# A change to a kernel

A Trainium2 kernel in raw Bass. Each change is traced through the code before it is run; then its result is given, and at the end why.

## The inputs

From the reference program:

~~~python
kernel_name = 'mk_flamingo_gated_d4_seqx_r8_5a6b1c'
~~~

The reference program's inputs, by name, type and shape:

~~~text
x: float32 [8, 56, 256]
ctx_2048: float32 [8, 1500, 256]
mask_BxS2_ik0: int32 [8, 1500]
mask_BxS2_bf1: bool [8, 1500]
g_xattn: float32 [4]
g_ffn: float32 [4]
L0_xattn_Wq: float32 [256, 256]
L0_xattn_bq: float32 [256]
L0_xattn_Wk: float32 [256, 256]
L0_xattn_bk: float32 [256]
L0_xattn_Wv: float32 [256, 256]
L0_xattn_bv: float32 [256]
L0_xattn_Wo: float32 [256, 256]
L0_xattn_bo: float32 [256]
L0_xattn_ln_gamma: float32 [256]
L0_xattn_ln_beta: float32 [256]
L0_xattn_residual_scale: float32 []
L0_ffn_w_gate_router: float32 [8, 256]
L0_ffn_w_gate_proj: float32 [8, 96, 256]
L0_ffn_w_up_proj: float32 [8, 96, 256]
L0_ffn_w_down_proj: float32 [8, 256, 96]
L1_xattn_Wq: float32 [256, 256]
L1_xattn_Wk: float32 [256, 64]
L1_xattn_Wv: float32 [256, 64]
L1_xattn_Wo: float32 [256, 256]
L1_ffn_gate_w: float32 [32, 256]
L1_ffn_Wg: float32 [32, 96, 256]
L1_ffn_Wu: float32 [32, 96, 256]
L1_ffn_Wd: float32 [32, 256, 96]
L2_xattn_Wq: float32 [256, 256]
L2_xattn_Wg: float32 [256, 256]
L2_xattn_bg: float32 [256]
L2_xattn_Wkv: float32 [512, 256]
L2_xattn_Wo: float32 [256, 256]
L2_ffn_W_router: float32 [256, 8]
L2_ffn_We_gate: float32 [8, 256, 176]
L2_ffn_We_up: float32 [8, 256, 176]
L2_ffn_We_down: float32 [8, 176, 256]
L2_ffn_Ws_gate: float32 [256, 352]
L2_ffn_Ws_up: float32 [256, 352]
L2_ffn_Ws_down: float32 [352, 256]
L3_xattn_Wq: float32 [256, 256]
L3_xattn_bq: float32 [256]
L3_xattn_Wkv: float32 [256, 512]
L3_xattn_bkv: float32 [512]
L3_xattn_Wp: float32 [256, 256]
L3_xattn_bp: float32 [256]
L3_ffn_wa: float32 [256, 16]
L3_ffn_rg: float32 [16, 256, 128]
L3_ffn_rgb: float32 [16, 128]
L3_ffn_rw1: float32 [16, 256, 128]
L3_ffn_rb1: float32 [16, 128]
L3_ffn_rw2: float32 [16, 128, 256]
L3_ffn_rb2: float32 [16, 256]
L3_ffn_sg: float32 [2, 256, 128]
L3_ffn_sgb: float32 [2, 128]
L3_ffn_sw1: float32 [2, 256, 128]
L3_ffn_sb1: float32 [2, 128]
L3_ffn_sw2: float32 [2, 128, 256]
L3_ffn_sb2: float32 [2, 256]
~~~

## The kernel

This version passes the check below. Parts that the changes do not touch are left out, as marked.

~~~python
import math
import numpy as np
import concourse.bass as bass
from concourse import mybir
from contextlib import ExitStack
FP32 = mybir.dt.float32
BF16 = mybir.dt.bfloat16
U32 = mybir.dt.uint32
I32 = mybir.dt.int32
U8 = mybir.dt.uint8
ALU = mybir.AluOpType
ACT = mybir.ActivationFunctionType
X_AXIS = mybir.AxisListType.X
XY_AXES = mybir.AxisListType.XY
B, S, D = 8, 56, 256
N_TOK = B * S
TT, NT = 112, 4
T = 1500
# ... lines 19 to 26 left out
class Stage:
# ... lines 28 to 33 left out
    def sem(self, name):
        self.semaphores.append(self.stack.enter_context(self.nc.semaphore(f"{self.name}_{name}")))
        return self.semaphores[-1]
    def sems(self, name, n):
        return [self.sem(f"{name}{k}") for k in range(n)]
# ... lines 39 to 59 left out
def in_order(engine, sem, start=0):
    count = [start]
    def link(instruction):
        count[0] += 1
        instruction.then_inc(sem, 1)
        engine.wait_ge(sem, count[0])
        return count[0]
    return link
# ... lines 68 to 92 left out
def norm_stage(P, k):
    nc = P.nc
    with Stage(nc, f"norm{k}") as st:
# ... lines 96 to 102 left out
        xn_ready, turned_done = st.sem("xn_ready"), st.sems("turned_done", KT)
        block = st.block()
        @block.vector
        def _(dve):
            link = in_order(dve, dve_step)
# ... lines 108 to 132 left out
def ffn_stage(P, k, E, n, F, routing, weight_e, biased=False):
    nc, dram = P.nc, P.dram
    with Stage(nc, f"ffn{k}") as st:
# ... lines 136 to 163 left out
        w_loaded, act_ready, gate_done = st.sems("w_loaded", 2), st.sems("act_ready", 2), st.sems("gate_done", 2)
        up_done, h_ready = st.sems("up_done", 2), st.sems("h_ready", 2)
        down_done, acc_done = st.sems("down_done", 2), st.sems("acc_done", 2)
# ... lines 167 to 221 left out
        def _(act):
# ... lines 223 to 225 left out
            elif routing == "sigmoid":
# ... lines 227 to 240 left out
        def _(dve):
            link = in_order(dve, dve_step)
# ... lines 243 to 253 left out
            else:
# ... lines 255 to 270 left out
                elif routing == "sigmoid":
# ... lines 272 to 330 left out
def xattn0_stage(P):
    nc, dram = P.nc, P.dram
    HH = 8
    with Stage(nc, "xa0") as st:
# ... lines 335 to 337 left out
        mask_i = st.sb("mask_i", [KP, B * KN], I32)
        keep = st.sb("keep", [KP, B * KN])
# ... lines 340 to 343 left out
        ctxT = [st.sb(f"ctxT{s}", [128, KT, T]) for s in range(2)]
        kT = [st.sb(f"kT{s}", [128, 2, T]) for s in range(2)]
# ... lines 346 to 351 left out
        num, den, rden, unit = (st.sb(n, [128, S]) for n in ("num", "den", "rden", "unit"))
# ... lines 353 to 359 left out
        loaded, ctx_loaded = st.sem("loaded"), st.sems("ctx_loaded", 2)
        q_done, q_ready = st.sem("q_done"), st.sem("q_ready")
        proj_done, proj_free = st.sems("proj_done", 2), st.sems("proj_free", 2)
        qblk_ready, att_done = st.sems("qblk_ready", 2), st.sems("att_done", 2)
        score_done, clip_done = st.sems("score_done", 3), st.sems("clip_done", 3)
        exp_done, pv_done, acc_done = st.sems("exp_done", 3), st.sems("pv_done", 3), st.sems("acc_done", 3)
        den_done, taken = st.sem("den_done"), st.sems("taken", 2)
        dve_step, scale_ready = st.sem("dve_step"), st.sems("scale_ready", 2)
# ... lines 368 to 376 left out
        def _(sp):
# ... lines 378 to 382 left out
            with sp.Fori(0, B // 2) as i:
# ... lines 384 to 388 left out
        def _(pe):
# ... lines 390 to 396 left out
            with pe.Fori(0, B // 2) as i:
                for s in range(2):
# ... lines 399 to 414 left out
                    def weigh(m):
# ... lines 416 to 431 left out
                    for m in range(M):
# ... lines 433 to 437 left out
                        if m >= 2:
                            weigh(m - 2)
                        if m == KN + 4:
                            total(0)
                    weigh(M - 2)
                    weigh(M - 1)
                    total(1)
            pe.wait_ge(taken[1], B + 1)
# ... lines 446 to 451 left out
        def _(pool):
            nc.gpsimd.memset(zeros[:], 0.0).then_inc(zeros_ready, 1)
            pool.wait_ge(zeros_ready, 1)
            with pool.Fori(0, B // 2) as i:
# ... lines 456 to 478 left out
        def _(act):
# ... lines 480 to 483 left out
            with act.Fori(0, B // 2) as i:
# ... lines 485 to 504 left out
        def _(dve):
            link = in_order(dve, dve_step)
# ... lines 507 to 509 left out
            with dve.Fori(0, B // 2) as i:
                for s in range(2):
# ... lines 512 to 520 left out
                    def take(h):
# ... lines 522 to 534 left out
                        done(nc.vector.tensor_reduce(den[:], den_m[:].rearrange("p a q -> p q a"), X_AXIS, ALU.add))
                        done(nc.vector.tensor_reduce(num[:], num_m[:].rearrange("p a q -> p q a"), X_AXIS, ALU.add))
                        done(nc.vector.reciprocal(rden[:], den[:]))
                        done(nc.vector.tensor_tensor(unit[:], den[:], rden[:], ALU.mult))
# ... lines 539 to 550 left out
            link = in_order(dve, dve_step, 2 + 9 * 2 * B)
# ... lines 552 to 568 left out
def xattn1_stage(P):
    nc, dram = P.nc, P.dram
    G, HG, GD = 4, 4, 64
    R, NR = 128, 7
    KA = GD + 3
    with Stage(nc, "xa1") as st:
# ... lines 575 to 579 left out
        ctxT = [st.sb(f"ctxT{s}", [128, KT, T]) for s in range(2)]
        kA = [st.sb(f"kA{s}", [KA, T]) for s in range(2)]
        v = [st.sb(f"v{s}", [KP, KN, GD]) for s in range(2)]
        qA = [st.sb(f"qA{s}", [KA, G, HG, S]) for s in range(2)]
        keep = [st.sb(f"keep{s}", [GD + 1, T], U8) for s in range(2)]
        probs = [st.sb(f"probs{r}", [R, T]) for r in range(2)]
        probsT = [st.sb(f"probsT{r}", [KP, KN, R]) for r in range(2)]
        negmax, den, rden = st.sb("negmax", [R, NR]), st.sb("den", [R, NR]), st.sb("rden", [R, NR])
        num_m = st.sb("num_m", [GD, G, HG, S])
        score_ps = st.ps("score", [128, 3, 512])
        turn_ps = [st.ps(f"turn{r}", [128, 512]) for r in range(2)]
        pv_ps = st.ps("pv", [GD, 1024])
        proj_ps = st.ps("proj", [128, 512])
        loaded, ctx_loaded, keep_loaded = st.sem("loaded"), st.sems("ctx_loaded", 2), st.sems("keep_loaded", 2)
        q_done, q_ready = st.sem("q_done"), st.sem("q_ready")
        proj_done, proj_free = st.sem("proj_done"), st.sem("proj_free")
        qA_ready, mask_ready, pv_done = st.sems("qA_ready", 2), st.sems("mask_ready", 2), st.sems("pv_done", 2)
        score_done, max_done, exp_done, norm_done = (st.sem("score_done"), st.sem("max_done"), st.sem("exp_done"),
                                                     st.sem("norm_done"))
        turn_done, turn_free = st.sems("turn_done", 2), st.sems("turn_free", 2)
# ... lines 600 to 607 left out
        def _(sp):
# ... lines 609 to 615 left out
            with sp.Fori(0, B // 2) as i:
# ... lines 617 to 622 left out
        def _(pe):
# ... lines 624 to 632 left out
            with pe.Fori(0, B // 2) as i:
# ... lines 634 to 685 left out
            pe.wait_ge(taken, B + 1)
# ... lines 687 to 692 left out
        def _(pool):
            with pool.Fori(0, B // 2) as i:
# ... lines 695 to 703 left out
        def _(act):
# ... lines 705 to 707 left out
            with act.Fori(0, B // 2) as i:
                for s in range(2):
# ... lines 710 to 723 left out
                    for r in range(NR):
                        act.wait_ge(max_done, NR * b + r + 1)
                        nc.scalar.activation(probs[r % 2][:], score_ps[:, :, 0:KC], ACT.Exp, bias=negmax[:, r:r + 1],
                                             accum_out=den[:, r:r + 1]).then_inc(exp_done, 1)
# ... lines 728 to 731 left out
        def _(dve):
# ... lines 733 to 740 left out
            with dve.Fori(0, B // 2) as i:
                for s in range(2):
# ... lines 743 to 747 left out
                    for r in range(NR):
# ... lines 749 to 755 left out
                        nc.vector.reciprocal(rden[:, r:r + 1], den[:, r:r + 1]).then_inc(dve_step, 1)
# ... lines 757 to 772 left out
def xattn2_stage(P):
    nc, dram = P.nc, P.dram
    with Stage(nc, "xa2") as st:
# ... lines 776 to 781 left out
        ctxT = [st.sb(f"ctxT{s}", [128, KT, T]) for s in range(2)]
# ... lines 783 to 791 left out
        loaded, ctx_loaded = st.sem("loaded"), st.sems("ctx_loaded", 2)
        q_done, q_low, q_exp, gate_done, gate_ready = (st.sem("q_done"), st.sem("q_low"), st.sem("q_exp"),
                                                       st.sem("gate_done"), st.sem("gate_ready"))
        kv_done, low_done, relu_done, exp_done = (st.sems(n, RING) for n in ("kv_done", "low_done", "relu_done", "exp_done"))
        fk_done, used = st.sems("fk_done", RING), st.sems("used", RING)
        v_done = st.sems("v_done", RING)
        sum_done, sum_read, out_done, out_read = st.sems("sum_done", 2), st.sem("sum_read"), st.sem("out_done"), st.sem("out_read")
# ... lines 799 to 804 left out
        def _(sp):
# ... lines 806 to 809 left out
            with sp.Fori(0, B // 2) as i:
# ... lines 811 to 815 left out
        def _(pe):
# ... lines 817 to 825 left out
            with pe.Fori(0, B // 2) as i:
# ... lines 827 to 860 left out
            pe.wait_ge(out_read, B + 1)
# ... lines 862 to 867 left out
        def _(act):
# ... lines 869 to 875 left out
            with act.Fori(0, B // 2) as i:
# ... lines 877 to 886 left out
        def _(dve):
# ... lines 888 to 898 left out
            with dve.Fori(0, B // 2) as i:
# ... lines 900 to 937 left out
def xattn3_stage(P):
    nc = P.nc
    P.kT_dram = nc.dram_tensor("k_parts", (3, D, B, T), BF16).ap()
    P.qT_dram = nc.dram_tensor("q_parts", (3, D, N_TOK), BF16).ap()
    with Stage(nc, "xa3") as keep:
        values = keep.sb("values", [128, B * KN * D])
        P.v32 = values[0:KP].rearrange("p (n d) -> p n d", d=D)
        halves = values[0:KP].bitcast(BF16).rearrange("p (a n) -> p a n", a=4)
        P.v8 = values[0:KP].bitcast(BF16)[:, 0:B * KN * D].rearrange("p (n d) -> p n d", d=D)
# ... lines 947 to 955 left out
def xattn3_keys(P):
    nc, dram = P.nc, P.dram
    KE = KP + 1
    with Stage(nc, "xa3k") as st:
        wkv, bkv = st.sb("wkv", [128, KT, 2 * D]), st.sb("bkv", [128, 2 * D])
        ident16 = st.sb("ident16", [128, 128], BF16)
        ctxT = [st.sb(f"ctxT{s}", [128, KT, T]) for s in range(2)]
# ... lines 963 to 967 left out
        turned = [st.sb(f"turned{h}", [128, T], BF16) for h in range(2)]
# ... lines 969 to 971 left out
        turn_ps = [st.ps(f"turn{h}", [128, 2, 1024], BF16) for h in range(2)]
        loaded, ctx_loaded, ident_ready = st.sem("loaded"), st.sems("ctx_loaded", 2), st.sem("ident_ready")
        kv_done, kv_read = st.sems("kv_done", RING), st.sems("kv_read", RING)
        dve_step, ints_ready, khat_done = st.sem("dve_step"), st.sem("ints_ready"), st.sem("khat_done")
        part_done, rest_done = st.sems("part_done", 3), st.sems("rest_done", 2)
        turn_done, copied, stored = st.sems("turn_done", 2), st.sems("copied", 2), st.sems("stored", 2)
# ... lines 978 to 983 left out
        def steps(engine, batch):
            with engine.Fori(0, B // 2 - 1) as i:
                for s in range(2):
                    batch(2 * i + s, s, 2)
            batch(B - 2, 0, 1)
            batch(B - 1, 1, 0)
        @block.sync
        def _(sp):
# ... lines 992 to 1003 left out
            with sp.Fori(0, B // 2 - 1) as i:
# ... lines 1005 to 1008 left out
            for b in range(B - 2, B):
                store(b)
            for h in range(2):
                sp.wait_ge(stored[h], 16 * 3 * B + 1)
        @block.tensor
        def _(pe):
# ... lines 1015 to 1022 left out
            def turn(b, x):
# ... lines 1024 to 1030 left out
            def batch(b, s, more):
                turns = {5: 0, 9: 1, 11: 2}
                for n in range(KN):
                    if n + RING < KN:
                        if more:
                            project(b + 1, 1 - s, n + RING)
                    elif more == 2:
                        project(b + 2, s, n + RING - KN)
                    if n in turns:
                        turn(b, turns[n])
# ... lines 1041 to 1048 left out
        def _(pool):
# ... lines 1050 to 1052 left out
            def batch(b, s, more):
                pool.wait_ge(part_done[1], b + 1)
                nc.gpsimd.tensor_tensor(kb[s][:], kb[s][:], part[1][:], ALU.subtract).then_inc(rest_done[1], 1)
                if more:
                    khat(b + 1, 1 - s)
            khat(0, 0)
            steps(pool, batch)
        @block.scalar
        def _(act):
            def batch(b, s, more):
                for x, source in enumerate((khat_done, rest_done[0], rest_done[1])):
                    act.wait_ge(source, b + 1)
                    nc.scalar.activation(part[x][:], kb[s][:], ACT.Copy).then_inc(part_done[x], 1)
                    for h in range(2):
                        act.wait_ge(turn_done[h], 3 * b + x + 1)
                        act.wait_ge(stored[h], 16 * (3 * b + x) + 1)
                        nc.scalar.activation(turned[h][:].rearrange("p (a n t) -> p a n t", a=2, n=6),
                                             turn_ps[h][:, :, 0:6 * KE].rearrange("p a (n t) -> p a n t", t=KE)[:, :, :, 0:KP], ACT.Copy)\
                            .then_inc(copied[h], 1)
            steps(act, batch)
        @block.vector
        def _(dve):
            def read(b, s, n):
                dve.wait_ge(kv_done[n % RING], RU * b + n // RING + 1)
                nc.vector.tensor_tensor(kb[s][:, n, :], kv_ps[n % RING][0:KP, 0:D], bkv[0:KP, 0:D], ALU.add)
                nc.vector.tensor_tensor(P.v32[:, bass.ds(b * KN + n, 1), :].rearrange("p o d -> p (o d)"),
                                        kv_ps[n % RING][0:KP, D:2 * D], bkv[0:KP, D:2 * D], ALU.add)\
                    .then_inc(kv_read[n % RING], 1)
            def quantise(b, s, after_another):
                dve.wait_ge(kv_read[RING - 1], RU * b + RU + 1)
                count = [0]
                def done(ins):
                    count[0] += 1
                    ins.then_inc(dve_step, 1)
                    dve.wait_ge(dve_step, 6 * b + count[0] + 1)
                done(nc.vector.tensor_reduce(scale[s][:].rearrange("p n h -> p (n h)"), by_head(kb[s][:]), X_AXIS, ALU.max,
                                             apply_absolute_value=True))
                done(nc.vector.tensor_scalar(scale[s][:], scale[s][:], 1.0 / 127.0, 1e-8, ALU.mult, ALU.max))
                done(nc.vector.reciprocal(inv[s][:], scale[s][:]))
                if after_another:
                    dve.wait_ge(khat_done, b)
                done(nc.vector.tensor_tensor(by_head(ints[:]), by_head(kb[s][:]), wide(inv[s][:]), ALU.mult))
                nc.vector.tensor_scalar(ints[:], ints[:], ROUND, -ROUND, ALU.add, ALU.add).then_inc(ints_ready, 1)
                largest(b, done)
            def largest(b, done):
                done(nc.vector.tensor_reduce(vmax_b[:], P.v32[:, bass.ds(b * KN, KN), :].rearrange("p n d -> p d n"), X_AXIS, ALU.max,
                                             apply_absolute_value=True))
                done(nc.vector.tensor_tensor(P.vmax[:], P.vmax[:], vmax_b[:], ALU.max))
            def batch(b, s, more):
                if more:
                    dve.wait_ge(part_done[2], b + 1)
                for n in range(KN):
                    if more:
                        read(b + 1, 1 - s, n)
                    if n == 7:
                        dve.wait_ge(part_done[0], b + 1)
                        nc.vector.tensor_tensor(kb[s][:], kb[s][:], part[0][:], ALU.subtract).then_inc(rest_done[0], 1)
                if more:
                    quantise(b + 1, 1 - s, True)
            dve.wait_ge(loaded, 32)
            nc.vector.tensor_copy(ident16[:], P.ident[:]).then_inc(ident_ready, 1)
            nc.vector.memset(P.vmax[:], 0.0).then_inc(dve_step, 1)
            for n in range(KN):
                read(0, 0, n)
            quantise(0, 0, False)
            steps(dve, batch)
def xattn3_values_queries(P):
    nc, dram = P.nc, P.dram
    with Stage(nc, "xa3q") as st:
        wq, bq = st.sb("wq", [128, KT, D]), st.sb("bq", [128, D])
        vscaled = [st.sb(f"vscaled{r}", [KP, KN, D]) for r in range(2)]
        vinv, vdiag = st.sb("vinv", [128, 2]), st.sb("vdiag", [128, 2, 128])
        vinv_row = st.sb("vinv_row", [KP, D])
        q, qi, = st.sb("q", [TT, NT, D]), st.sb("qi", [TT, NT, D])
        scale, inv = st.sb("scale", [TT, NT, H]), st.sb("inv", [TT, NT, H])
        part = [st.sb(f"part{x}", [TT, NT, D], BF16) for x in range(3)]
        ident16 = st.sb("ident16", [128, 128], BF16)
        partT = st.sb("partT", [128, 3, 2, N_TOK], BF16)
        q_ps = st.ps("q_ps", [128, NT, D])
        vt_ps, row_ps = st.ps("vt", [128, 512]), st.ps("row", [128, 512])
        turn_ps = [st.ps(f"turn{r}", [128, 1024], BF16) for r in range(2)]
        loaded, q_done, vt_done = st.sem("loaded"), st.sem("q_done"), st.sem("vt_done")
# ... lines 1135 to 1141 stand in the diff
                if b > first:
                    engine.wait_ge(rounded_v[r], b - first)
                engine.tensor_tensor(vscaled[r][:], P.v32[:, b * KN:(b + 1) * KN, :],
                                     vinv_row[:].unsqueeze(1).broadcast_to([KP, KN, D]), ALU.mult).then_inc(scaled_v[r], 1)
                engine.wait_ge(scaled_v[r], b - first + 1)
                if r:
                    engine.wait_ge(scaled_v[0], b // 2 + 1)
                engine.tensor_scalar(P.v8[:, b * KN:(b + 1) * KN, :], vscaled[r][:], ROUND, -ROUND, ALU.add, ALU.add).then_inc(rounded_v[r], 1)
        @block.sync
        def _(sp):
            sp.dma_start(wq[:], dram["x3_wq"].rearrange("(c p) n -> p c n", p=128)).then_inc(loaded, 16)
            sp.dma_start(bq[:], dram["x3_bq"]).then_inc(loaded, 16)
            for x in range(3):
                sp.wait_ge(copied, 2 * x + 2)
                sp.dma_start(P.qT_dram[x].rearrange("(h p) t -> p h t", p=128), partT[:, x]).then_inc(stored, 16)
            sp.wait_ge(stored, 48)
        @block.tensor
        def _(pe):
            load_wait(pe, loaded, 2)
            for j in range(NT):
                for c in range(KT):
                    last = nc.tensor.matmul(q_ps[0:TT, j, :], P.xnT[:, c, j * TT:(j + 1) * TT], wq[:, c, :],
                                            start=(c == 0), stop=(c == KT - 1))
            last.then_inc(q_done, 1)
            pe.wait_ge(parts_done, 1)
            for x in range(3):
                for h in range(2):
                    k = 2 * x + h
                    if k >= 2:
                        pe.wait_ge(copied, k - 1)
                    for j in range(NT):
                        last = nc.tensor.transpose(turn_ps[k % 2][:, j * TT:(j + 1) * TT], part[x][:, j, h * 128:(h + 1) * 128],
                                                   ident16[0:TT, 0:TT])
                    last.then_inc(turn_done, 1)
            for h in range(2):
                last = nc.tensor.transpose(vt_ps[:, h * KP:(h + 1) * KP], P.vmax[:, h * 128:(h + 1) * 128], P.ident[0:KP, 0:KP])
            last.then_inc(vt_done, 1)
            pe.wait_ge(diag_done, 1)
            for h in range(2):
                last = nc.tensor.matmul(row_ps[0:KP, h * 128:(h + 1) * 128], P.ones[:, 0:KP], vdiag[:, h, :], start=True, stop=True)
            last.then_inc(row_done, 1)
        @block.scalar
        def _(act):
            for k in range(6):
                act.wait_ge(turn_done, k + 1)
                nc.scalar.activation(partT[:, k // 2, k % 2, :], turn_ps[k % 2][:, 0:N_TOK], ACT.Copy).then_inc(copied, 1)
        @block.vector
        def _(dve):
            link = in_order(dve, dve_step)
            load_wait(dve, loaded, 2)
            nc.vector.tensor_copy(ident16[:], P.ident[:])
            dve.wait_ge(q_done, 1)
            link(nc.vector.tensor_tensor(q[:], q_ps[0:TT], bq[0:TT, :].unsqueeze(1).broadcast_to([TT, NT, D]), ALU.add))
            link(nc.vector.tensor_scalar(q[:], q[:], 0.25, None, ALU.mult))
            def groups(t):
                return t.rearrange("p j (h e) -> p (j h) e", e=HD)
            def wide(t):
                return t.rearrange("p j h -> p (j h)").unsqueeze(2).broadcast_to([TT, NT * H, HD])
            link(nc.vector.tensor_reduce(scale[:].rearrange("p j h -> p (j h)"), groups(q[:]), X_AXIS, ALU.max, apply_absolute_value=True))
            link(nc.vector.tensor_scalar(scale[:], scale[:], 1.0 / 127.0, 1e-8, ALU.mult, ALU.max))
            link(nc.vector.reciprocal(inv[:], scale[:]))
            link(nc.vector.tensor_tensor(groups(qi[:]), groups(q[:]), wide(inv[:]), ALU.mult))
            link(nc.vector.tensor_scalar(qi[:], qi[:], ROUND, -ROUND, ALU.add, ALU.add))
            link(nc.vector.tensor_tensor(groups(q[:]), groups(qi[:]), wide(scale[:]), ALU.mult))
            for x in range(2):
                link(nc.vector.tensor_copy(part[x][:], q[:]))
                link(nc.vector.tensor_tensor(q[:], q[:], part[x][:], ALU.subtract))
            nc.vector.tensor_copy(part[2][:], q[:]).then_inc(parts_done, 1)
            dve.wait_ge(vt_done, 1)
            link(nc.vector.tensor_reduce(P.v_scale[:], vt_ps[:, 0:2 * KP].rearrange("p (h t) -> p h t", h=2), X_AXIS, ALU.max))
            link(nc.vector.tensor_scalar(P.v_scale[:], P.v_scale[:], 1.0 / 127.0, 1e-8, ALU.mult, ALU.max))
            link(nc.vector.reciprocal(vinv[:], P.v_scale[:]))
            for h in range(2):
                last = nc.vector.tensor_scalar(vdiag[:, h, :], P.ident[:], vinv[:, h:h + 1], None, ALU.mult)
            last.then_inc(diag_done, 1)
            dve.wait_ge(row_done, 1)
            nc.vector.tensor_copy(vinv_row[:], row_ps[0:KP, 0:D]).then_inc(inv_ready, 1)
            dve.wait_ge(inv_ready, 1)
            quantise(nc.vector, 0, 0, VB)
        @block.gpsimd
        def _(pool):
            pool.wait_ge(inv_ready, 1)
            quantise(nc.gpsimd, 1, VB, B)
def attend_order(*streams):
    return [(name, k) for _, name, k in sorted((first + k * step, name, k) for name, count, first, step in streams for k in range(count))]
def xattn3_attend(P):
    nc, dram = P.nc, P.dram
    NK = B * KN
    CHUNK = 2 * KC
    NC = B * T // CHUNK
    NA = NT * NC
    NG = NK // 3
    PER_A, PER_G = NA // 2, NG // 2
    QUARTERS = 4
# ... lines 1236 to 1246 stand in the diff
        qB = [st.sb(f"qB{s}", [128, N_TOK], BF16) for s in range(2)]
        vpad = P.vpad
        zeros, ones16 = st.sb("zeros", [KP, N_TOK], BF16), st.sb("ones16", [KP, HD], BF16)
        ident16 = st.sb("ident16", [128, 128], BF16)
        e = [st.sb(f"e{r}", [KP, 3, N_TOK]) for r in range(2)]
        r8 = [st.sb(f"r8{r}", [KP, 3, N_TOK], BF16) for r in range(2)]
        negmax, esum = ([st.sb(f"{n}{s}", [TT, NT, NC]) for s in range(2)] for n in ("negmax", "esum"))
        diff, corr = st.sb("diff", [TT, NT, NC]), st.sb("corr", [TT, NT, NC])
        negm, m_rest = st.sb("negm", [TT, NT]), st.sb("m_rest", [TT, NT])
        m_parts = st.sb("m_parts", [TT, NT, MROWS], BF16)
        den, rden_h = st.sb("den", [TT, NT]), st.sb("rden_h", [TT, NT])
        ln255 = st.sb("ln255", [128, 1])
        first_ps = [st.ps(f"first{p}", [128, 2, 512]) for p in range(2)]
# ... lines 1260 to 1266 stand in the diff
        keys_scored, keys_exp = st.sem("keys_scored"), st.sem("keys_exp")
        split_done, mT_done, m_ready = st.sem("split_done"), st.sem("mT_done"), st.sem("m_ready")
        diff_done, corr_done = st.sem("diff_done"), st.sem("corr_done")
        round_done, pv_done = st.sems("round_done", 2), st.sems("pv_done", 2)
        dve_step, half_done, half_read = st.sem("dve_step"), st.sem("half_done"), st.sem("half_read")
        pool_step = st.sem("pool_step")
        st.start_at_one(first_summed, keys_exp, round_done, pv_done)
        block = st.block()
        @block.sync
        def _(sp):
            def load_queries(t, loaded, row):
                for g in range(6):
                    sp.dma_start(t[g * HD:(g + 1) * HD, :], P.qT_dram[Q_PART[g], bass.ds(row, HD), :]).then_inc(loaded, 16)
            def load_keys(s, quarter, row):
                b0, nb = quarter * B // QUARTERS, B // QUARTERS
                for g in range(6):
                    sp.dma_start(kS[s][g * HD:(g + 1) * HD, b0 * T:(b0 + nb) * T].rearrange("p (b t) -> p b t", b=nb),
                                 P.kT_dram[K_PART[g], bass.ds(row, HD), b0:b0 + nb, :]).then_inc(k_loaded[s][quarter], 16)
            for s in range(2):
                load_queries(qA[s], qA_loaded[s], s * HD)
                for quarter in range(QUARTERS):
                    load_keys(s, quarter, s * HD)
                load_queries(qB[s], qB_loaded[s], s * HD)
            with sp.Fori(0, H // 2 - 1) as i:
                for s in range(2):
                    h = 2 * i + s
                    sp.wait_ge(first_scored[1], PER_A * h + PER_A)
                    load_queries(qA[s], qA_loaded[s], (h + 2) * HD)
                    for quarter in range(QUARTERS):
                        sp.wait_ge(keys_scored, NG * h + GQ * (quarter + 1))
                        load_keys(s, quarter, (h + 2) * HD)
                    load_queries(qB[s], qB_loaded[s], (h + 2) * HD)
        @block.gpsimd
# ... lines 1300 to 1305 stand in the diff
            for s in range(2):
                nc.gpsimd.tensor_tensor(vpad[s][:, :, s * HD:(s + 1) * HD], P.v8[:, :, s * HD:(s + 1) * HD], ones_wide, ALU.mult)\
                    .then_inc(vpad_ready[s], 1)
            with pool.Fori(0, H // 2 - 1) as i:
                for s in range(2):
                    h = 2 * i + s
                    pool.wait_ge(pv_done[1], PER_G * h + PER_G + 1)
                    nc.gpsimd.tensor_tensor(vpad[s][:, :, bass.ds(i % 4 * (2 * HD) + s * HD, HD)], P.v8[:, :, 0:HD], P.v8[:, :, 0:HD],
                                            ALU.subtract).then_inc(pool_step, 1)
                    pool.wait_ge(pool_step, 3 + h + 1)
                    nc.gpsimd.tensor_tensor(vpad[s][:, :, bass.ds((i + 1) % 4 * (2 * HD) + s * HD, HD)], P.v8[:, :, bass.ds((h + 2) * HD, HD)],
                                            ones_wide, ALU.mult).then_inc(vpad_ready[s], 1)
        @block.tensor
        def _(pe):
            def first(h, s, hs, a):
                p, c, j = a % 2, a // NT, a % NT
                if a == 0:
                    pe.wait_ge(qA_loaded[s], 96 * hs + 96)
                if a % (NA // QUARTERS) == 0:
                    pe.wait_ge(k_loaded[s][a // (NA // QUARTERS)], 96 * hs + 96)
                pe.wait_ge(first_summed[p], PER_A * h + a // 2 + 1)
                for k in range(2):
                    t0 = c * CHUNK + k * KC
                    last = nc.tensor.matmul(first_ps[p][0:TT, k, 0:KC], qA[s][:, j * TT:(j + 1) * TT],
                                            kS[s][:, t0:t0 + KC], start=True, stop=True)
                last.then_inc(first_scored[p], 1)
            def turn(h):
                pe.wait_ge(split_done, h + 1)
                pe.wait_ge(keys_exp, NG * h + 1)
                for j in range(NT):
                    last = nc.tensor.transpose(mT_ps[:, j * TT:(j + 1) * TT], m_parts[:, j, :], ident16[0:TT, 0:TT])
                last.then_inc(mT_done, 1)
            def keys(h, s, hs, g):
                if g == 0:
                    pe.wait_ge(m_ready, h + 1)
                    pe.wait_ge(qB_loaded[s], 96 * hs + 96)
                pe.wait_ge(keys_exp, NG * h + g + 1)
                for k in range(3):
                    t0 = (3 * g + k) * KP
                    last = nc.tensor.matmul(keys_ps[0:KP, k, 0:N_TOK], kS[s][:, t0:t0 + KP], qB[s][:], start=True, stop=True)
                last.then_inc(keys_scored, 1)
            def weigh(h, s, hs, g):
                if g == 0:
                    pe.wait_ge(vpad_ready[s], hs + 1)
                pe.wait_ge(round_done[g % 2], PER_G * h + g // 2 + 2)
                for k in range(3):
                    last = nc.tensor.matmul(out_ps[:, 0:N_TOK], vpad[s][:, 3 * g + k, :], r8[g % 2][:, k, :],
                                            start=False, stop=False, skip_group_check=True)
                last.then_inc(pv_done[g % 2], 1)
            def head(i, s, more=2):
# ... lines 1356 to 1365 stand in the diff
                        keys(h, s, i, k + 2)
                    elif what == "keys" and more:
                        keys(*following, k + 2 - NG)
# ... lines 1369 to 1382 stand in the diff
                nc.tensor.matmul(out_ps[:, 0:N_TOK], zeros[:, 0:128], zeros[:], start=True, stop=False, skip_group_check=True)
                with pe.Fori(4 * half, 4 + 3 * half) as i:
                    for s in range(2):
                        head(i, s)
                if half:
                    head(H // 2 - 1, 0, more=1)
                    head(H // 2 - 1, 1, more=0)
                nc.tensor.matmul(out_ps[:, 0:N_TOK], zeros[:, 0:128], zeros[:], start=False, stop=True, skip_group_check=True)\
                    .then_inc(half_done, 1)
        @block.scalar
        def _(act):
            def first(h, s, a):
                p, c, j = a % 2, a // NT, a % NT
                act.wait_ge(max_done, NA * h + a + 1)
                nc.scalar.activation(first_ps[p][0:TT, :, 0:KC], first_ps[p][0:TT, :, 0:KC], ACT.Exp,
                                     bias=negmax[s][:, j, c:c + 1], accum_out=esum[s][:, j, c:c + 1]).then_inc(first_summed[p], 1)
            def rows(h, s):
                act.wait_ge(mT_done, h + 1)
                nc.scalar.activation(qB[s][QROWS:QROWS + MROWS, :], mT_ps[:, 0:N_TOK], ACT.Copy).then_inc(m_ready, 1)
            def correction(h):
                act.wait_ge(diff_done, h + 1)
                nc.scalar.activation(corr[:], diff[:], ACT.Exp).then_inc(corr_done, 1)
            def exponential(h, g):
                act.wait_ge(keys_scored, NG * h + g + 1)
                act.wait_ge(round_done[g % 2], PER_G * h + g // 2 + 1)
                nc.scalar.activation(e[g % 2][:], keys_ps[0:KP, :, 0:N_TOK], ACT.Exp, bias=ln255[0:KP, :]).then_inc(keys_exp, 1)
            def head(i, s, more=2):
                h = 2 * i + s
                for what, k in attend_order(*ACT_ORDER):
                    if what == "exp":
                        exponential(h, k)
                    elif what == "first" and k + AHEAD < NA and more:
                        first(h + 1, 1 - s, k + AHEAD)
                    elif what == "first" and k + AHEAD >= NA and more == 2:
                        first(h + 2, s, k + AHEAD - NA)
                    elif what == "rows" and more:
                        rows(h + 1, 1 - s)
                    elif what == "corr" and more:
                        correction(h + 1)
            act.wait_ge(prep, 1)
            for a in range(NA):
                first(0, 0, a)
            for a in range(AHEAD):
                first(1, 1, a)
                if a == 0:
                    rows(0, 0)
                    correction(0)
            for half in range(2):
                with act.Fori(4 * half, 4 + 3 * half) as i:
                    for s in range(2):
                        head(i, s)
                if half:
                    head(H // 2 - 1, 0, more=1)
                    head(H // 2 - 1, 1, more=0)
        @block.vector
        def _(dve):
            def first(h, s, a):
                p, c, j = a % 2, a // NT, a % NT
                dve.wait_ge(first_scored[p], PER_A * h + a // 2 + 1)
                nc.vector.tensor_reduce(negmax[s][:, j, c:c + 1], first_ps[p][0:TT, :, 0:KC], XY_AXES, ALU.max, negate=True)\
                    .then_inc(max_done, 1)
            def split(h, s):
                steps = [0]
                def done(ins):
                    steps[0] += 1
                    ins.then_inc(dve_step, 1)
                    dve.wait_ge(dve_step, 8 * h + steps[0])
                dve.wait_ge(max_done, NA * h + NA)
                done(nc.vector.tensor_reduce(negm[:], negmax[s][:], X_AXIS, ALU.min))
                done(nc.vector.tensor_copy(m_parts[:, :, 0], negm[:]))
                done(nc.vector.tensor_tensor(m_rest[:], negm[:], m_parts[:, :, 0], ALU.subtract))
                done(nc.vector.tensor_copy(m_parts[:, :, 1], m_rest[:]))
                done(nc.vector.tensor_tensor(m_rest[:], m_rest[:], m_parts[:, :, 1], ALU.subtract))
                nc.vector.tensor_copy(m_parts[:, :, 2], m_rest[:]).then_inc(split_done, 1)
                nc.vector.tensor_tensor(diff[:], negm[:].unsqueeze(2).broadcast_to([TT, NT, NC]), negmax[s][:], ALU.subtract)\
                    .then_inc(diff_done, 1)
            def denominators(h, s):
                steps = [5]
                def done(ins):
                    steps[0] += 1
                    ins.then_inc(dve_step, 1)
                    dve.wait_ge(dve_step, 8 * h + steps[0])
                dve.wait_ge(corr_done, h + 1)
                done(nc.vector.tensor_tensor(corr[:], corr[:], esum[s][:], ALU.mult))
                done(nc.vector.tensor_reduce(den[:], corr[:], X_AXIS, ALU.add))
                done(nc.vector.reciprocal(rden_h[:], den[:]))
                nc.vector.tensor_scalar(P.rden[:, :, bass.ds(h, 1)].rearrange("p j o -> p (j o)"), rden_h[:], 1.0 / 255.0, None, ALU.mult)
            def rounded(h, g):
                dve.wait_ge(keys_exp, NG * h + g + 2)
                dve.wait_ge(pv_done[g % 2], PER_G * h + g // 2 + 1)
                nc.vector.tensor_scalar(r8[g % 2][:], e[g % 2][:], ROUND, -ROUND, ALU.add, ALU.add).then_inc(round_done[g % 2], 1)
            def head(i, s, more=2):
                h = 2 * i + s
                for what, k in attend_order(*DVE_ORDER):
                    if what == "round":
                        rounded(h, k)
                    elif what == "first" and k + AHEAD < NA and more:
                        first(h + 1, 1 - s, k + AHEAD)
                    elif what == "first" and k + AHEAD >= NA and more == 2:
                        first(h + 2, s, k + AHEAD - NA)
                    elif what == "split" and more:
# ... lines 1484 to 1491 stand in the diff
            nc.vector.memset(ln255[:], math.log(255.0))
            nc.vector.tensor_copy(ident16[:], P.ident[:]).then_inc(prep, 1)
            for a in range(NA):
                first(0, 0, a)
            split(0, 0)
            for a in range(AHEAD):
                first(1, 1, a)
            denominators(0, 0)
            for half in range(2):
                with dve.Fori(4 * half, 4 + 3 * half) as i:
                    for s in range(2):
                        head(i, s)
                if half:
                    head(H // 2 - 1, 0, more=1)
                    head(H // 2 - 1, 1, more=0)
                dve.wait_ge(half_done, half + 1)
                nc.vector.tensor_scalar(P.oT[:, half, :], out_ps[:, 0:N_TOK], P.v_scale[:, half:half + 1], None, ALU.mult).then_inc(half_read, 1)
def xattn3_out(P):
    nc, dram = P.nc, P.dram
    with Stage(nc, "xa3o") as st:
        wp, bp = st.sb("wp", [128, 2, D]), st.sb("bp", [128, D])
        wide = st.sb("wide", [TT, NT, D])
        delta = st.sb("delta", [TT, NT, D])
        turn_ps = [st.ps(f"turn{h}", [128, 512]) for h in range(2)]
        o_ps = st.ps("o", [128, NT, D])
        loaded, wide_done, turn_done, oT_ready, o_done = (
            st.sem(n) for n in ("loaded", "wide_done", "turn_done", "oT_ready", "o_done"))
        dve_step = st.sem("dve_step")
        block = st.block()
        @block.sync
        def _(sp):
            sp.dma_start(wp[:], dram["x3_wp"].rearrange("(c p) n -> p c n", p=128)).then_inc(loaded, 16)
            sp.dma_start(bp[:], dram["x3_bp"]).then_inc(loaded, 16)
        @block.tensor
        def _(pe):
            pe.wait_ge(wide_done, 1)
            for h in range(2):
                for j in range(NT):
                    last = nc.tensor.transpose(turn_ps[h][:, j * TT:(j + 1) * TT], wide[:, j, h * 128:(h + 1) * 128],
                                               P.ident[0:TT, 0:TT])
                last.then_inc(turn_done, 1)
            load_wait(pe, loaded, 2)
            pe.wait_ge(oT_ready, 2)
            for j in range(NT):
                for h in range(2):
                    last = nc.tensor.matmul(o_ps[0:TT, j, :], P.oT[:, h, j * TT:(j + 1) * TT], wp[:, h, :],
                                            start=(h == 0), stop=(h == 1))
            last.then_inc(o_done, 1)
        @block.vector
        def _(dve):
            link = in_order(dve, dve_step)
            nc.vector.tensor_copy(wide[:].rearrange("p j (h e) -> p (j h) e", e=HD),
                                  P.rden[:].rearrange("p j h -> p (j h)").unsqueeze(2).broadcast_to([TT, NT * H, HD])).then_inc(wide_done, 1)
            for h in range(2):
                dve.wait_ge(turn_done, h + 1)
                nc.vector.tensor_tensor(P.oT[:, h, :], P.oT[:, h, :], turn_ps[h][:, 0:N_TOK], ALU.mult).then_inc(oT_ready, 1)
            dve.wait_ge(o_done, 1)
            link(nc.vector.tensor_tensor(delta[:], o_ps[0:TT], bp[0:TT, :].unsqueeze(1).broadcast_to([TT, NT, D]), ALU.add))
            nc.vector.scalar_tensor_tensor(P.x[:], delta[:], P.gates[0:TT, 3:4], P.x[:], ALU.mult, ALU.add)
def finish_stage(P):
    with Stage(P.nc, "finish") as st:
        stored = st.sem("stored")
        block = st.block()
        @block.sync
        def _(sp):
            sp.dma_start(P.out.rearrange("(j p) d -> p j d", p=TT), P.x[:]).then_inc(stored, 16)
            sp.wait_ge(stored, 16)
def build_program(nc, dram, out):
    P = Program(nc, dram, out)
    with ExitStack() as stack:
        def sb(name, shape, dt=FP32):
            return stack.enter_context(nc.sbuf_tensor("s_" + name, shape, dt))
        P.x, P.xn = sb("x", [TT, NT, D]), sb("xn", [TT, NT, D])
        P.xnT = sb("xnT", [128, KT, N_TOK])
        P.ident, P.ones = sb("ident", [128, 128]), sb("ones", [128, 128])
        P.head_mask, P.iota = sb("head_mask", [128, 8]), sb("iota", [128, 32])
        P.gates = sb("gates", [128, 9])
        setup_stage(P)
        stages = [
# ... lines 1571 to 1586 left out
def laid_out(i):
# ... lines 1588 to 1590 left out
    def rows(a):
        return np.broadcast_to(a, (128, a.size))
    def halves(a):
        return a.reshape(2, 128).T
# ... lines 1595 to 1600 left out
    d["g_xattn"], d["g_ffn"] = rows(i["g_xattn"]), rows(i["g_ffn"])
    d["rs"] = rows(i["L0_xattn_residual_scale"].reshape(1))
    for n, s in (("wq", "Wq"), ("wk", "Wk"), ("wv", "Wv"), ("wo", "Wo")):
        d[f"x0_{n}"] = i[f"L0_xattn_{s}"].T
    d["x0_bq"], d["x0_bk"] = halves(i["L0_xattn_bq"]), halves(i["L0_xattn_bk"])
    for n, s in (("bv", "bv"), ("bo", "bo"), ("gamma", "ln_gamma"), ("beta", "ln_beta")):
        d[f"x0_{n}"] = rows(i[f"L0_xattn_{s}"])
    d["mask0"] = i["mask_BxS2_ik0"].reshape(B * KN, KP).T
# ... lines 1609 to 1613 left out
    d["f0_router"] = i["L0_ffn_w_gate_router"].T
    d["f0_w_in"] = gate_up(tr(i["L0_ffn_w_gate_proj"]), tr(i["L0_ffn_w_up_proj"]))
    d["f0_w_down"] = tr(i["L0_ffn_w_down_proj"])
    d["f1_router"] = i["L1_ffn_gate_w"].T
# ... lines 1618 to 1644 left out
    d["x1_k_rows"] = np.stack([np.arange(T, dtype=np.float32), np.ones(T, np.float32)])
    d["x2_wq"], d["x2_wg"], d["x2_wkv"], d["x2_wo"] = (i[f"L2_xattn_{s}"].T for s in ("Wq", "Wg", "Wkv", "Wo"))
# ... lines 1647 to 1650 left out
    d["x3_bq"], d["x3_bp"], d["x3_bkv"] = rows(i["L3_xattn_bq"]), rows(i["L3_xattn_bp"]), rows(i["L3_xattn_bkv"])
    return {k: A(v) for k, v in d.items()}
def kernel(**inputs):
# ... lines 1654 to 1661 left out
    return got.results[0]["out"].reshape(B, S, D)
~~~

## The check

Each version is built for the chip and then run in the instruction-level simulator with its race detector on. The run must end, and the outputs must be finite and agree with the reference within bounds. A version can fail by a data race, a semaphore race, a deadlock, NaN or inf, wrong values, a read of memory that it has not written, or a refusal by the build. The simulator fills memory that was never written with NaN and refuses most reads of bytes that still belong to an earlier tile.

## Change 1, to the kernel above

~~~diff
--- before.py
+++ after.py
@@ -1135,7 +1135,7 @@
         diag_done, row_done, dve_step, inv_ready = (st.sem(n) for n in ("diag_done", "row_done", "dve_step", "inv_ready"))
         scaled_v, rounded_v = st.sems("scaled_v", 2), st.sems("rounded_v", 2)
         parts_done, turn_done, copied, stored = st.sem("parts_done"), st.sem("turn_done"), st.sem("copied"), st.sem("stored")
-        VB = 6
+        VB = 7
         block = st.block()
         def quantise(engine, r, first, end):
             for b in range(first, end):
@@ -1236,11 +1236,11 @@
     GQ = NG // QUARTERS
     QROWS, MROWS = 6 * HD, 3
     K_PART, Q_PART = (0, 0, 0, 1, 1, 2), (0, 1, 2, 0, 1, 0)
-    AHEAD = 4
+    AHEAD, PE_AHEAD = 4, 7
     A_STEP = NG / NA
-    PE_ORDER = [("first", NA, -0.3, A_STEP), ("keys", NG, 1.55, 1.0), ("weigh", NG, 2.1, 1.0), ("turn", 1, 31.54, 1.0)]
-    ACT_ORDER = [("first", NA, 0.3, A_STEP), ("exp", NG, 0.0, 1.0), ("rows", 1, 31.7, 1.0), ("corr", 1, 30.1, 1.0)]
-    DVE_ORDER = [("first", NA, -0.8, A_STEP), ("round", NG, 0.85, 1.0), ("split", 1, 29.6, 1.0), ("den", 1, 31.3, 1.0)]
+    PE_ORDER = [("first", NA, 1.8, A_STEP), ("keys", NG, 1.55, 1.0), ("weigh", NG, 2.4, 1.0), ("turn", 1, 31.24, 1.0)]
+    ACT_ORDER = [("first", NA, 0.2, A_STEP), ("exp", NG, 0.0, 1.0), ("rows", 1, 31.7, 1.0), ("corr", 1, 30.1, 1.0)]
+    DVE_ORDER = [("first", NA, -0.5, A_STEP), ("round", NG, 0.85, 1.0), ("split", 1, 29.6, 1.0), ("den", 1, 31.6, 1.0)]
     with Stage(nc, "xa3a") as st:
         kS = [st.sb(f"kS{s}", [128, B * T], BF16) for s in range(2)]
         qA = [st.sb(f"qA{s}", [128, N_TOK], BF16) for s in range(2)]
@@ -1260,7 +1260,7 @@
         keys_ps = st.ps("keys", [128, 3, 512])
         out_ps = st.ps("out", [128, 512])
         mT_ps = keys_ps[QROWS:QROWS + MROWS, 0, :].bitcast(BF16)
-        prep, vpad_ready = st.sem("prep"), st.sems("vpad_ready", 2)
+        prep, ones_rows, vpad_ready = st.sem("prep"), st.sem("ones_rows"), st.sems("vpad_ready", 2)
         qA_loaded, qB_loaded = st.sems("qA_loaded", 2), st.sems("qB_loaded", 2)
         k_loaded = [st.sems(f"k_loaded{s}_", QUARTERS) for s in range(2)]
         first_scored, first_summed, max_done = st.sems("first_scored", 2), st.sems("first_summed", 2), st.sem("max_done")
@@ -1300,6 +1300,9 @@
         def _(pool):
             link = in_order(pool, pool_step)
             ones_wide = ones16[:].unsqueeze(1).broadcast_to([KP, NK, HD])
+            fill = in_order(pool, ones_rows)
+            fill(nc.gpsimd.memset(kS[0][QROWS:, B * T // 2:], 1.0))
+            fill(nc.gpsimd.memset(kS[1][QROWS:, :], 1.0))
             link(nc.gpsimd.memset(ones16[:], 1.0))
             for s in range(2):
                 link(nc.gpsimd.memset(vpad[s], 0.0))
@@ -1356,10 +1359,10 @@
                 h = 2 * i + s
                 following, then = (h + 1, 1 - s, i + s), (h + 2, s, i + 1)
                 for what, k in attend_order(*PE_ORDER):
-                    if what == "first" and k + AHEAD < NA and more:
-                        first(*following, k + AHEAD)
-                    elif what == "first" and k + AHEAD >= NA and more == 2:
-                        first(*then, k + AHEAD - NA)
+                    if what == "first" and k + PE_AHEAD < NA and more:
+                        first(*following, k + PE_AHEAD)
+                    elif what == "first" and k + PE_AHEAD >= NA and more == 2:
+                        first(*then, k + PE_AHEAD - NA)
                     elif what == "turn" and more:
                         turn(h + 1)
                     elif what == "keys" and k + 2 < NG:
@@ -1369,14 +1372,20 @@
                     elif what == "weigh":
                         weigh(h, s, i, k)
             pe.wait_ge(prep, 1)
+            pe.wait_ge(ones_rows, 1)
             for a in range(NA):
                 first(0, 0, 0, a)
+            pe.wait_ge(ones_rows, 2)
             for a in range(AHEAD):
                 first(1, 1, 0, a)
                 if a == 1:
                     turn(0)
-            for g in range(2):
-                keys(0, 0, 0, g)
+            keys(0, 0, 0, 0)
+            for a in range(AHEAD, AHEAD + 2):
+                first(1, 1, 0, a)
+            keys(0, 0, 0, 1)
+            for a in range(AHEAD + 2, PE_AHEAD):
+                first(1, 1, 0, a)
             for half in range(2):
                 if half:
                     pe.wait_ge(half_read, 1)
@@ -1484,8 +1493,8 @@
                         split(h + 1, 1 - s)
                     elif what == "den" and more:
                         denominators(h + 1, 1 - s)
+            nc.vector.memset(kS[0][QROWS:, :B * T // 2], 1.0)
             for s in range(2):
-                nc.vector.memset(kS[s][QROWS:, :], 1.0)
                 nc.vector.memset(qA[s][QROWS:, :], 0.0)
                 nc.vector.memset(qB[s][QROWS:, :], 0.0)
             nc.vector.memset(zeros[:], 0.0)
~~~

### Trace

1. The hunks, in order.
 - `VB = 7`: the split of `quantise` between Vector and Pool, over `vscaled`, `P.v32`, `P.v8`, `scaled_v`, `rounded_v`.
 - `PE_AHEAD = 7` beside `AHEAD = 4`, and new offsets in the three order lists.
 - New semaphore `ones_rows`.
 - Two Pool memsets of rows 96 and up of `kS[0]` (second half of the columns) and `kS[1]`.
 - In the PE `head`, `first` now runs `PE_AHEAD` ahead; it touches `first_ps`, `first_summed`, `first_scored`.
 - PE prologue: waits on `ones_rows`, and `first(1, ...)` reaching a = 6, interleaved with `keys`.
 - Vector now fills only the first half of the columns of `kS[0]`.

2. Constants. `T` = 1500 with KP = 125, KN = 12 and KC = 500 fits the printed shapes, so NK = 96, CHUNK = 1000, NC = 12, NA = 48, NG = 32, PER_A = 24, PER_G = 16. HD = 16 and H = 16 follow from QROWS = 6 * HD = 96 and the loops `Fori(0, 4)`, `Fori(4, 7)` plus two heads. A_STEP = 2/3.

3. `VB = 7`. Vector takes b = 0 to 6 and Pool b = 7. Does Pool overwrite values that Vector still needs? `P.v8` for b = 7 occupies the bytes of `P.v32` from b = 3.5 to 4. Pool waits `scaled_v[0], b // 2 + 1` = 4, so Vector has scaled b = 0 to 3. Vector's own b = 6 writes over the bytes of b = 3, scaled long before behind its own `scaled_v` waits. That closes the question.

4. The ones rows. DMA writes rows 0 to 95 of `kS`; the memsets write rows 96 to 127, which do not overlap. Vector's half of `kS[0]` precedes the `prep` increment. Pool's half raises `ones_rows` to 1 and `kS[1]` raises it to 2, with `in_order` waiting between them. PE waits 1 before reading `kS[0]` and 2 before `kS[1]`. An SBUF memset is an ordinary Pool operation, and the start partition 96 is a quadrant start. All the rows are written before their first read.

5. PE prologue. Is there a cycle? `first(1, a=2)` needs ACT `first(1,0)`, which comes before `rows`. `turn(0)` precedes a = 2, so `rows(0,0)` can run. `first(1,4)` and `first(1,5)` need ACT's a = 2 and 3, all in ACT's prologue. `keys(0,1)` needs `exp 0`, the first entry of ACT's head 0. `first(1,6)` needs ACT a = 4, at key 0.2 right after `exp 0`, which needs Vector a = 4, at key -0.5 at the head of Vector's head 0. Vector reaches it after `denominators(0, 0)`, whose `corr_done` ACT has given. No cycle here.

6. Steady state across two heads in one loop. PE issues `first` a at key 2a/3 - 2.87, ACT at 2a/3 - 2.47, Vector at 2a/3 - 3.17. At the end of head h, PE issues for head h+2 a = 0 to 6 (k = 41 to 47), while ACT and Vector go only to a = 3 (k = 44 to 47). The last PE entries sort as follows: `turn` 31.24, `weigh 29` 31.4, `keys` for the next head 31.55, a = 4 at 31.8, `weigh 30` 32.4, a = 5 at 32.47, `keys` 32.55, a = 6 at 33.13, `weigh 31` 33.4. Entry a = 6 needs ACT a = 4, in ACT's next head at key 0.2, and Vector a = 4, first in Vector's next head. Vector gets there after round 31, which needs `exp 31` and `weigh 29`; `weigh 29` and the `keys` group that `exp 31` reads are both already ahead of a = 6 on PE. Inside a loop, then, the engines simply enter the next head before PE finishes this one.

7. Other waits in the steady state. `rows` at 31.7 on ACT follows a = 3 (31.53), whose PE entry is at 31.13, before `turn`. `keys` for the next head waits on `m_ready`, which those give. `exp g` needs round g-2, and round g needs `weigh g-2` (key g + 0.4 against g + 0.85). SP reloads `qA` and quarter 0 of `kS[s]` after head h has scored `first` and its first 8 key groups, well before PE's a = 0 of head h+2 at 29.13. These close.

8. The boundary between the halves is the place where step 6's assumption must be tested: can Vector always enter the next head while PE is still in this one? After its loop Vector runs
 `dve.wait_ge(half_done, half + 1)`
 before the loop of the second half. PE raises `half_done` on the closing `matmul(... start=False, stop=True ...)`, after the whole of its own loop.

9. Run it at half 0, i = 3, s = 1, so h = 7. `then` = (9, 1, 4). PE's k = 47 calls `first(9, 1, 4, 6)`: p = 0, and `pe.wait_ge(first_summed[0], PER_A * 9 + 3 + 1)` = 220. The semaphore starts at 1; heads 0 to 8 add 24 each on this parity, giving 217; a = 0 and 2 of head 9 give 219. The missing increment is ACT's `first(9, 1, 4)`.

10. Who gives it? In ACT it is k = 0 of head 8, with `act.wait_ge(max_done, 48 * 9 + 5)` = 437. Vector in head 7 ends at k = 47, a = 3, so `max_done` stands at 436. The 437th increment is Vector's `first(9, 1, 4)`, k = 0 of head 8, in the second `dve.Fori`, after the `half_done` wait. PE cannot issue `half_done` until a = 6 passes, and `weigh(7, ..., 31)` also stands behind it.

11. Could ACT or another engine break this? ACT has no half wait, but it stops at 437. Pool and SP increment neither `first_summed` nor `max_done`. Entries a = 4 and 5 need only ACT's a = 2 and 3, so they pass; a = 6 alone closes the loop. With a lead of 4 the PE stopped at a = 3, needing ACT's a = 1, which explains the earlier version. The Trainium skill describes engines as separate instruction streams that meet only through semaphores, so no stream can step past its own wait.

12. Weighing: the cycle PE `first_summed[0]` >= 220, ACT `max_done` >= 437, Vector `half_done` >= 1 follows from fixed program orders and arises on every schedule. The new memsets and the moved `VB` are ordered. No earlier fault appears on the printed lines. The forecast is that the run stops at the end of the first half with PE, ACT and Vector waiting on each other.

Verdict before the run: it deadlocks (chance of passing: 3 in 100).

### Result

The version deadlocked.

~~~text
DeadlockException: Deadlock detected!
simulate(): machine quiescent with 18 timeline(s) still parked — deadlock:
  Core 0: ACT waits for DVE, DVE waits for PE, PE waits for ACT.
  The program has branches, so an instruction said to be still to come may never run.
  Core 0: ACT is stuck at I-11445 (Activation, kernel.py:1406): xa3a_max_done (Sem232) is 436 and must be >= 437. DVE I-13455 (TensorReduce, kernel.py:1451) would add 1, but comes 4 instructions after I-13440, wher
~~~

## Trying a fix

Steps 9 to 11 found it: ACT lacks `max_done` 437 (now 436), and DVE's 437th increment follows its `half_done` wait; the message is cut there. `PE_AHEAD = 7` brings in a = 6. A lead of `AHEAD + 2` needs only sums ACT already gives; `PE_ORDER` must shift with it.

~~~diff
--- before.py
+++ after.py
@@ -1237,7 +1237,7 @@
     QROWS, MROWS = 6 * HD, 3
     K_PART, Q_PART = (0, 0, 0, 1, 1, 2), (0, 1, 2, 0, 1, 0)
-    AHEAD, PE_AHEAD = 4, 7
+    AHEAD, PE_AHEAD = 4, 6
     A_STEP = NG / NA
-    PE_ORDER = [("first", NA, 1.8, A_STEP), ("keys", NG, 1.55, 1.0), ("weigh", NG, 2.4, 1.0), ("turn", 1, 31.24, 1.0)]
+    PE_ORDER = [("first", NA, 1.8 - A_STEP, A_STEP), ("keys", NG, 1.55, 1.0), ("weigh", NG, 2.4, 1.0), ("turn", 1, 31.24, 1.0)]
     ACT_ORDER = [("first", NA, 0.2, A_STEP), ("exp", NG, 0.0, 1.0), ("rows", 1, 31.7, 1.0), ("corr", 1, 30.1, 1.0)]
     DVE_ORDER = [("first", NA, -0.5, A_STEP), ("round", NG, 0.85, 1.0), ("split", 1, 29.6, 1.0), ("den", 1, 31.6, 1.0)]
~~~

PE now ends head 7 with a = 5, which needs ACT's a = 3, so `half_done` follows. Entry a = 6 moves to the next head at key 1.13. The shifted offset keeps a = 3 at 31.13, ahead of `turn`; unshifted, it would stand at 31.8 behind the `keys` wait on `m_ready` and close another cycle. The empty last prologue range is harmless. The main risk is a fault in the second half, which never ran. Chance of passing: 91 in 100.

The patched version passed the check.

The run confirms that both halves now finish in the simulator, race detector on; the patched version was not run on a chip. The patch cures the fault and gives up one block of PE's lead in `first`, six instead of seven. The offset `1.8 - A_STEP` was not run apart from the lead, so the second cycle that the forecast names rests on the sorted keys alone. The printed code shows no other place to mend.

## Why change 1 failed

The rule comes from the code's waits: none may need an increment that comes only after it in program order, directly or through other engines. PE's `first` needs the sum made two blocks earlier, as `first_ps` has two buffers. At the end of the first loop PE may therefore lead ACT and Vector by at most two blocks. Before the change all three used `AHEAD`, which kept PE inside that limit.

A chip would hang too; the Trainium skill's page on hangs lists unsatisfiable semaphore waits.

The trace in hindsight. The trace's forecast was right, by the real cause. Steps 8 to 10 decided it, and the message prints the last pair of numbers. Step 11's account of a = 4 and 5 also fits the repair. Step 2 took KP, KN and KC, whose lines are left out, from shapes; 48 * 9 + 4 = 436 in the message fits NA = 48. Steps 3 and 4 named no second fault; the patched version keeps `VB = 7` and the `ones_rows` fills and passed, so both are settled for the simulator.

To carry over. When one engine's lead in a software pipeline is raised, compare the difference between the leads with the number of buffers, and test it at each place where another engine waits between loops for this engine's end-of-loop signal.
